# Ordering of the low-part split of the normalised input in the single-head attention layers

A Trainium2 kernel in raw Bass, reviewed for correctness before it was run.

## The reference

~~~python
import numpy as np
import jax
import jax.numpy as jnp
def _softmax(x, axis=-1):
    return jax.nn.softmax(x, axis=axis)
def _gelu(x):
    return jax.nn.gelu(x, approximate=True)
def _silu(x):
    return jax.nn.silu(x)
def _sigmoid(x):
    return jax.nn.sigmoid(x)
def _layernorm(x, axis=-1, eps=1e-05):
    m = jnp.mean(x, axis=axis, keepdims=True)
    v = jnp.var(x, axis=axis, keepdims=True)
    return (x - m) / jnp.sqrt(v + eps)
def _scatter_add(tgt, idx, src, axis=0):
    return tgt.at[idx].add(src)
def _segment_sum(src, seg, n):
    return jax.ops.segment_sum(src, seg, n)
kernel_name = 'mk_conv_seq_d4_conv_nchw512_r2_e73aa4'
def setup_inputs(seed: int=0):
    np.random.seed(seed)
    _w = jnp.asarray
    def _rec_inputs():
        import jax
        import jax.numpy as jnp
        _gk = jax.random.key(seed)
        x = 7.22e-05 + 1 * jax.random.normal(jax.random.fold_in(_gk, 1), (4, 256, 32, 32), jnp.float32)
        return x
    x = _rec_inputs()
    def _L0_conv_setup():
        import jax, jax.numpy as jnp
        import numpy as np
        B, C, H, W = (4, 256, 32, 32)
        C8 = C // 8
        EPS = 1e-05
        key = jax.random.key(seed)
        ks = jax.random.split(key, 8)
        s_in = 1.0 / np.sqrt(C)
        return {'x': jax.random.normal(ks[0], (B, C, H, W), jnp.float32), 'Wq': jax.random.normal(ks[1], (C8, C), jnp.float32) * s_in, 'bq': jnp.zeros((C8,), jnp.float32), 'Wk': jax.random.normal(ks[2], (C8, C), jnp.float32) * s_in, 'bk': jnp.zeros((C8,), jnp.float32), 'Wv': jax.random.normal(ks[3], (C, C), jnp.float32) * s_in, 'bv': jnp.zeros((C,), jnp.float32), 'gamma': jnp.asarray(0.1, jnp.float32), 'bn_w': jnp.ones((C,), jnp.float32), 'bn_b': jnp.zeros((C,), jnp.float32)}
    _L0_conv_all = _L0_conv_setup()
    _L0_conv_in = {k: v for k, v in _L0_conv_all.items() if k in ('Wq', 'bq', 'Wk', 'bk', 'Wv', 'bv', 'gamma', 'bn_w', 'bn_b')}
    del _L0_conv_all
    def _L1_conv_setup():
        import jax, jax.numpy as jnp
        import numpy as np
        import math
        C = 256
        G = 32
        EPS = 1e-05
        def _group_norm(x, gamma, beta):
            b, c, h, w = x.shape
            xg = x.reshape(b, G, c // G * h * w)
            mu = jnp.mean(xg, axis=-1, keepdims=True)
            var = jnp.var(xg, axis=-1, keepdims=True)
            xn = ((xg - mu) / jnp.sqrt(var + EPS)).reshape(b, c, h, w)
            return xn * gamma[None, :, None, None] + beta[None, :, None, None]
        key = jax.random.key(seed)
        ks = jax.random.split(key, 7)
        B, H, W = (16, 32, 32)
        x = jax.random.normal(ks[0], (B, C, H, W), dtype=jnp.float32)
        gamma = jnp.ones((C,), dtype=jnp.float32)
        beta = jnp.zeros((C,), dtype=jnp.float32)
        fan = 1.0 / math.sqrt(C)
        qkv_w = jax.random.uniform(ks[1], (3 * C, C), minval=-fan, maxval=fan, dtype=jnp.float32)
        qkv_b = jax.random.uniform(ks[2], (3 * C,), minval=-fan, maxval=fan, dtype=jnp.float32)
        proj_w = jax.random.uniform(ks[3], (C, C), minval=-fan, maxval=fan, dtype=jnp.float32)
        proj_b = jax.random.uniform(ks[4], (C,), minval=-fan, maxval=fan, dtype=jnp.float32)
        return {'x': x, 'gamma': gamma, 'beta': beta, 'qkv_w': qkv_w, 'qkv_b': qkv_b, 'proj_w': proj_w, 'proj_b': proj_b}
    _L1_conv_all = _L1_conv_setup()
    _L1_conv_in = {k: v for k, v in _L1_conv_all.items() if k in ('gamma', 'beta', 'qkv_w', 'qkv_b', 'proj_w', 'proj_b')}
    del _L1_conv_all
    def _L2_conv_setup():
        import jax, jax.numpy as jnp
        import numpy as np
        import math
        C = 256
        N_HEADS = 8
        N_GROUPS = 32
        EPS = 1e-05
        key = jax.random.key(seed)
        k1, k2, k3 = jax.random.split(key, 3)
        B, H, W = (4, 48, 48)
        x = jax.random.normal(k1, (B, C, H, W), dtype=jnp.float32)
        gn_w = jnp.ones((C,), jnp.float32)
        gn_b = jnp.zeros((C,), jnp.float32)
        qkv_w = jax.random.normal(k2, (3 * C, C), jnp.float32) * (1.0 / math.sqrt(C))
        qkv_b = jnp.zeros((3 * C,), jnp.float32)
        proj_w = jax.random.normal(k3, (C, C), jnp.float32) * (1.0 / math.sqrt(C))
        proj_b = jnp.zeros((C,), jnp.float32)
        return {'x': x, 'gn_w': gn_w, 'gn_b': gn_b, 'qkv_w': qkv_w, 'qkv_b': qkv_b, 'proj_w': proj_w, 'proj_b': proj_b}
    _L2_conv_all = _L2_conv_setup()
    _L2_conv_in = {k: v for k, v in _L2_conv_all.items() if k in ('gn_w', 'gn_b', 'qkv_w', 'qkv_b', 'proj_w', 'proj_b')}
    del _L2_conv_all
    def _L3_conv_setup():
        import jax, jax.numpy as jnp
        import numpy as np
        GROUPS = 32
        N_HEADS = 8
        EPS = 1e-05
        key = jax.random.key(seed)
        ks = jax.random.split(key, 4)
        B, C, H, W = (8, 256, 32, 32)
        x = jax.random.normal(ks[0], (B, C, H, W), dtype=jnp.float32)
        norm_scale = jnp.ones((C,), jnp.float32)
        norm_bias = jnp.zeros((C,), jnp.float32)
        qkv_w = jax.random.normal(ks[1], (3 * C, C), jnp.float32) * C ** (-0.5)
        qkv_b = jnp.zeros((3 * C,), jnp.float32)
        proj_w = jax.random.normal(ks[2], (C, C), jnp.float32) * C ** (-0.5)
        proj_b = jnp.zeros((C,), jnp.float32)
        return {'x': x, 'norm_scale': norm_scale, 'norm_bias': norm_bias, 'qkv_w': qkv_w, 'qkv_b': qkv_b, 'proj_w': proj_w, 'proj_b': proj_b}
    _L3_conv_all = _L3_conv_setup()
    _L3_conv_in = {k: v for k, v in _L3_conv_all.items() if k in ('norm_scale', 'norm_bias', 'qkv_w', 'qkv_b', 'proj_w', 'proj_b')}
    del _L3_conv_all
    return {'x': x, 'L0_conv_Wq': _L0_conv_in['Wq'], 'L0_conv_bq': _L0_conv_in['bq'], 'L0_conv_Wk': _L0_conv_in['Wk'], 'L0_conv_bk': _L0_conv_in['bk'], 'L0_conv_Wv': _L0_conv_in['Wv'], 'L0_conv_bv': _L0_conv_in['bv'], 'L0_conv_gamma': _L0_conv_in['gamma'], 'L0_conv_bn_w': _L0_conv_in['bn_w'], 'L0_conv_bn_b': _L0_conv_in['bn_b'], 'L1_conv_gamma': _L1_conv_in['gamma'], 'L1_conv_beta': _L1_conv_in['beta'], 'L1_conv_qkv_w': _L1_conv_in['qkv_w'], 'L1_conv_qkv_b': _L1_conv_in['qkv_b'], 'L1_conv_proj_w': _L1_conv_in['proj_w'], 'L1_conv_proj_b': _L1_conv_in['proj_b'], 'L2_conv_gn_w': _L2_conv_in['gn_w'], 'L2_conv_gn_b': _L2_conv_in['gn_b'], 'L2_conv_qkv_w': _L2_conv_in['qkv_w'], 'L2_conv_qkv_b': _L2_conv_in['qkv_b'], 'L2_conv_proj_w': _L2_conv_in['proj_w'], 'L2_conv_proj_b': _L2_conv_in['proj_b'], 'L3_conv_norm_scale': _L3_conv_in['norm_scale'], 'L3_conv_norm_bias': _L3_conv_in['norm_bias'], 'L3_conv_qkv_w': _L3_conv_in['qkv_w'], 'L3_conv_qkv_b': _L3_conv_in['qkv_b'], 'L3_conv_proj_w': _L3_conv_in['proj_w'], 'L3_conv_proj_b': _L3_conv_in['proj_b']}
def reference(x, L0_conv_Wq, L0_conv_bq, L0_conv_Wk, L0_conv_bk, L0_conv_Wv, L0_conv_bv, L0_conv_gamma, L0_conv_bn_w, L0_conv_bn_b, L1_conv_gamma, L1_conv_beta, L1_conv_qkv_w, L1_conv_qkv_b, L1_conv_proj_w, L1_conv_proj_b, L2_conv_gn_w, L2_conv_gn_b, L2_conv_qkv_w, L2_conv_qkv_b, L2_conv_proj_w, L2_conv_proj_b, L3_conv_norm_scale, L3_conv_norm_bias, L3_conv_qkv_w, L3_conv_qkv_b, L3_conv_proj_w, L3_conv_proj_b):
    import jax
    import jax.numpy as jnp
    def _L0_conv_ref(x, Wq, bq, Wk, bk, Wv, bv, gamma, bn_w, bn_b):
        import jax, jax.numpy as jnp
        import numpy as np
        B, C, H, W = (4, 256, 32, 32)
        C8 = C // 8
        EPS = 1e-05
        b, c, h, w = x.shape
        n = h * w
        xf = x.reshape(b, c, n)
        q = jnp.einsum('kc,bcn->bkn', Wq, xf) + bq[None, :, None]
        k = jnp.einsum('kc,bcn->bkn', Wk, xf) + bk[None, :, None]
        v = jnp.einsum('dc,bcn->bdn', Wv, xf) + bv[None, :, None]
        energy = jnp.einsum('bki,bkj->bij', q, k)
        attn = jax.nn.softmax(energy, axis=-1)
        out = jnp.einsum('bcj,bij->bci', v, attn).reshape(b, c, h, w)
        out = gamma * out + x
        mean = jnp.mean(out, axis=(0, 2, 3), keepdims=True)
        var = jnp.var(out, axis=(0, 2, 3), keepdims=True)
        out = (out - mean) * jax.lax.rsqrt(var + EPS)
        out = out * bn_w[None, :, None, None] + bn_b[None, :, None, None]
        return out
    def _L1_conv_ref(x, gamma, beta, qkv_w, qkv_b, proj_w, proj_b):
        import jax, jax.numpy as jnp
        import numpy as np
        import math
        C = 256
        G = 32
        EPS = 1e-05
        def _group_norm(x, gamma, beta):
            b, c, h, w = x.shape
            xg = x.reshape(b, G, c // G * h * w)
            mu = jnp.mean(xg, axis=-1, keepdims=True)
            var = jnp.var(xg, axis=-1, keepdims=True)
            xn = ((xg - mu) / jnp.sqrt(var + EPS)).reshape(b, c, h, w)
            return xn * gamma[None, :, None, None] + beta[None, :, None, None]
        b, c, h, w = x.shape
        hn = _group_norm(x, gamma, beta)
        qkv = jnp.einsum('bchw,oc->bohw', hn, qkv_w) + qkv_b[None, :, None, None]
        q, k, v = jnp.split(qkv, 3, axis=1)
        q = q.reshape(b, c, h * w).transpose(0, 2, 1)
        k = k.reshape(b, c, h * w).transpose(0, 2, 1)
        v = v.reshape(b, c, h * w).transpose(0, 2, 1)
        scale = 1.0 / math.sqrt(c)
        attn = jax.nn.softmax(jnp.einsum('bnc,bmc->bnm', q, k) * scale, axis=-1)
        out = jnp.einsum('bnm,bmc->bnc', attn, v)
        out = out.transpose(0, 2, 1).reshape(b, c, h, w)
        out = jnp.einsum('bchw,oc->bohw', out, proj_w) + proj_b[None, :, None, None]
        return x + out
    def _L2_conv_ref(x, gn_w, gn_b, qkv_w, qkv_b, proj_w, proj_b):
        import jax, jax.numpy as jnp
        import numpy as np
        import math
        C = 256
        N_HEADS = 8
        N_GROUPS = 32
        EPS = 1e-05
        b, c, h, w = x.shape
        T = h * w
        xf = x.reshape(b, c, T)
        xg = xf.reshape(b, N_GROUPS, c // N_GROUPS, T)
        mean = xg.mean(axis=(2, 3), keepdims=True)
        var = xg.var(axis=(2, 3), keepdims=True)
        xn = (xg - mean) * jax.lax.rsqrt(var + EPS)
        xn = xn.reshape(b, c, T) * gn_w[None, :, None] + gn_b[None, :, None]
        qkv = jnp.einsum('oc,bct->bot', qkv_w, xn) + qkv_b[None, :, None]
        ch = c // N_HEADS
        qkv = qkv.reshape(b * N_HEADS, 3 * ch, T)
        q, k, v = jnp.split(qkv, 3, axis=1)
        scale = 1.0 / math.sqrt(math.sqrt(ch))
        weight = jnp.einsum('bct,bcs->bts', q * scale, k * scale)
        weight = jax.nn.softmax(weight.astype(jnp.float32), axis=-1).astype(qkv.dtype)
        a = jnp.einsum('bts,bcs->bct', weight, v).reshape(b, c, T)
        hout = jnp.einsum('oc,bct->bot', proj_w, a) + proj_b[None, :, None]
        return (xn + hout).reshape(b, c, h, w)
    def _L3_conv_ref(x, norm_scale, norm_bias, qkv_w, qkv_b, proj_w, proj_b):
        import jax, jax.numpy as jnp
        import numpy as np
        GROUPS = 32
        N_HEADS = 8
        EPS = 1e-05
        B, C, H, W = x.shape
        T = H * W
        xf = x.reshape(B, C, T)
        xg = xf.astype(jnp.float32).reshape(B, GROUPS, C // GROUPS, T)
        mean = xg.mean(axis=(2, 3), keepdims=True)
        var = xg.var(axis=(2, 3), keepdims=True)
        xn = ((xg - mean) * jax.lax.rsqrt(var + EPS)).reshape(B, C, T)
        xn = (xn * norm_scale[:, None] + norm_bias[:, None]).astype(x.dtype)
        qkv = jnp.einsum('oc,bct->bot', qkv_w, xn) + qkv_b[:, None]
        ch = C // N_HEADS
        qkv_h = qkv.reshape(B * N_HEADS, 3 * ch, T)
        q, k, v = (qkv_h[:, :ch], qkv_h[:, ch:2 * ch], qkv_h[:, 2 * ch:])
        scale = ch ** (-0.25)
        weight = jnp.einsum('bct,bcs->bts', q * scale, k * scale)
        weight = jax.nn.softmax(weight.astype(jnp.float32), axis=-1).astype(qkv.dtype)
        a = jnp.einsum('bts,bcs->bct', weight, v).reshape(B, C, T)
        h = jnp.einsum('oc,bct->bot', proj_w, a) + proj_b[:, None]
        return (xf + h).reshape(B, C, H, W)
    def _gn(v, G=32, eps=1e-05):
        B_, C_, H_, W_ = v.shape
        g = v.reshape(B_, G, C_ // G, H_, W_)
        m = jnp.mean(g, axis=(2, 3, 4), keepdims=True)
        s = jnp.var(g, axis=(2, 3, 4), keepdims=True)
        return ((g - m) / jnp.sqrt(s + eps)).reshape(v.shape)
    def _ln_c(v, eps=1e-06):
        m = jnp.mean(v, axis=1, keepdims=True)
        s = jnp.var(v, axis=1, keepdims=True)
        return (v - m) / jnp.sqrt(s + eps)
    def _ln_t(v, eps=1e-05):
        m = jnp.mean(v, axis=-1, keepdims=True)
        s = jnp.var(v, axis=-1, keepdims=True)
        return (v - m) / jnp.sqrt(s + eps)
    def _to_tokens(v):
        B_, C_, H_, W_ = v.shape
        return v.reshape(B_, C_, H_ * W_).transpose(0, 2, 1)
    def _from_tokens(t, like):
        B_, C_, H_, W_ = like.shape
        return t.transpose(0, 2, 1).reshape(B_, C_, H_, W_)
    x = _L0_conv_ref(x, L0_conv_Wq, L0_conv_bq, L0_conv_Wk, L0_conv_bk, L0_conv_Wv, L0_conv_bv, L0_conv_gamma, L0_conv_bn_w, L0_conv_bn_b)
    x = _L1_conv_ref(x, L1_conv_gamma, L1_conv_beta, L1_conv_qkv_w, L1_conv_qkv_b, L1_conv_proj_w, L1_conv_proj_b)
    x = _L2_conv_ref(x, L2_conv_gn_w, L2_conv_gn_b, L2_conv_qkv_w, L2_conv_qkv_b, L2_conv_proj_w, L2_conv_proj_b)
    x = _L3_conv_ref(x, L3_conv_norm_scale, L3_conv_norm_bias, L3_conv_qkv_w, L3_conv_qkv_b, L3_conv_proj_w, L3_conv_proj_b)
    return x
_drawn_inputs = setup_inputs
def setup_inputs(seed=0):
    import zlib
    import numpy as np
    out = dict(_drawn_inputs(seed))
    spreads = {'L0_conv_bq': (0.0, 0.491),
     'L0_conv_bk': (0.0, 0.8),
     'L0_conv_bv': (0.0, 0.8),
     'L0_conv_bn_w': (1.0, 0.2),
     'L0_conv_bn_b': (0.0, 0.1),
     'L1_conv_gamma': (1.0, 0.6),
     'L1_conv_beta': (0.0, 0.1),
     'L2_conv_gn_w': (1.0, 0.2),
     'L2_conv_gn_b': (0.0, 0.1),
     'L2_conv_qkv_b': (0.0, 0.1),
     'L2_conv_proj_b': (0.0, 0.1),
     'L3_conv_norm_scale': (1.0, 0.2),
     'L3_conv_norm_bias': (0.0, 0.1),
     'L3_conv_qkv_b': (0.0, 0.1),
     'L3_conv_proj_b': (0.0, 0.1)}
    factors = {}
    for name, (base, spread) in spreads.items():
        noise = np.random.default_rng([zlib.crc32(name.encode()), seed]).standard_normal(out[name].shape)
        drawn = base * np.exp(spread * noise) if base else spread * noise
        out[name] = jnp.asarray(drawn.astype(out[name].dtype))
    for name, factor in factors.items():
        out[name] = (out[name] * factor).astype(out[name].dtype)
    return out
~~~

## The kernel before

This version failed with a data race:

~~~text
RaceCondition: Single-core race (core 0)
READ(XN) without proper synchronization with prior op WRITE(XN) which is DVE instruction #186, but this READ is only synchronized with DVE instructions through #185.
Prior Instruction I-3593 : DVE TensorScalarPtr out=[dt.float32@XN_set:[[2048, 128], [1, 1024]]] in=[dt.float32@X_set:[[8192, 128], [1, 1024]], dt.float32@SCB_set:[[16, 128], [1, 1]], dt.float32@SCB_set+1:[[16, 128], [1, 1]]] op0=AluOpType.mult reverse0=False op1=AluOpType.add reverse1=False apply_transpose=False is_tensor_scalar_addr=False is_scalar_tensor_tensor=False is_tensor_tensor_scan=False negate_second_output=False  update:S[xn_done_1]++1
Current Instruction I-3596 : DVE TensorTensor wait:S[xh_done_1]>=1 out=[dt.float32r@XL_set:[[2048, 128], [1, 1024]]] in=[dt.float32@XN_set:[[2048, 128], [1, 1024]], dt.float32@XH_set:[[2048, 128], [1, 1024]]] op=AluOpType.subtract  update:S[xl_done_1]++1
~~~

Parts that the change does not touch are left out, as marked.

~~~python
from contextlib import ExitStack
import concourse.bass as bass
from concourse import mybir
ALU = mybir.AluOpType
ACT = mybir.ActivationFunctionType
AX = mybir.AxisListType
F32 = mybir.dt.float32
F32R = mybir.dt.float32r
BF16 = mybir.dt.bfloat16
B, C, N = 4, 256, 1024
PART = 128
CT = C // PART
NT = N // PART
HALF = N // 2
HEADS, CH = 8, 32
QUADH = 4
GROUPS = HEADS // QUADH
K0 = C // 8
STACK = 3 * CH
EPS = 1e-5
STEPS = 2 * NT * QUADH
DIRECT = 2
ADDS = NT - DIRECT - 1
STACK_DMAS = 6
PC = {"gamma0": 0, "bnw": 1, "bnb": 3, "bqk0": 5}
# ... lines 26 to 29 left out
NPAR = PC["bv0"] + 2
def attention_stack(nc, x, w0, w1, w2, w3, wp1, wp2, wp3, par_d, ident_d, gmat_d, out):
    with ExitStack() as ctx:
        def sb(name, shape, dt=F32, scope=ctx):
            return scope.enter_context(nc.sbuf_tensor(name, shape, dt))
        def sem(name):
            return ctx.enter_context(nc.semaphore(name))
        X = sb("X", [PART, B, CT, N])
        PAR = sb("PAR", [PART, NPAR])
# ... lines 39 to 41 left out
        VAR = sb("VAR", [PART, CT])
        RSTD = sb("RSTD", [PART, CT])
        MH = sb("MH", [PART, B * CT])
        MV = sb("MV", [PART, CT, 2])
        TMP = sb("TMP", [PART, CT])
        BNS = sb("BNS", [PART, CT, B * 2, 6])
        psD = ctx.enter_context(nc.psum_tensor("psD", [PART, 2, N], F32))
        psA = ctx.enter_context(nc.psum_tensor("psA", [PART, 2, HALF], F32))
        psO = ctx.enter_context(nc.psum_tensor("psO", [PART, 2, HALF], F32))
# ... lines 51 to 67 left out
        def single_heads():
            with ExitStack() as stage:
                XH = sb("XH", [PART, CT, N], F32R, stage)
                XL = sb("XL", [PART, CT, N], F32R, stage)
                XN = sb("XN", [PART, CT * N], F32, stage)
                KH = sb("KH", [PART, 2, N], F32R, stage)
                KL = sb("KL", [PART, 2, N], F32R, stage)
                QH = sb("QH", [PART, 2, N], F32R, stage)
                QL = sb("QL", [PART, 2, N], F32R, stage)
                VH = sb("VH", [PART, NT, C], F32R, stage)
                VL = sb("VL", [PART, NT, C], F32R, stage)
                PR = sb("P", [PART, 2, N], F32, stage)
                PTH = sb("PTH", [PART, 2, NT, HALF], F32R, stage)
                PTL = sb("PTL", [PART, 2, NT, HALF], F32R, stage)
                AH = sb("AH", [PART, CT, HALF], F32R, stage)
                AL = sb("AL", [PART, CT, HALF], F32R, stage)
                WH = sb("WH", [PART, CT, 3 * C], F32R, stage)
                WL = sb("WL", [PART, CT, 3 * C], F32R, stage)
                WPH = sb("WPH", [PART, CT, C], F32R, stage)
                WPL = sb("WPL", [PART, CT, C], F32R, stage)
                NM = sb("NM", [PART, 4], F32, stage)
                SS = sb("SS", [PART, 4], F32, stage)
                RS = sb("RS", [PART, 4], F32, stage)
                GBV = sb("GBV", [PART, CT], F32, stage)
                BNF = sb("BNF", [PART, CT, 2], F32, stage)
                MB = sb("MB", [PART, CT, B, 2], F32, stage)
                GSB = sb("GSB", [PART, CT, B, 2], F32, stage)
                VRB = sb("VRB", [PART, CT, B], F32, stage)
                RGB = sb("RGB", [PART, CT, B], F32, stage)
                SCB = sb("SCB", [PART, CT, B, 2], F32, stage)
# ... lines 98 to 107 left out
                def one_head(layer):
# ... lines 109 to 111 left out
                    NQK = 4 if L1 else 1
# ... lines 113 to 118 left out
                    av_full, a_high, av_free = sem("av_full" + n), sem("a_high" + n), sem("av_free" + n)
                    xn_done, xh_done, xl_done = sem("xn_done" + n), sem("xh_done" + n), sem("xl_done" + n)
                    bn_done = sem("batch_normed" + n)
                    stacked, shifted = sem("stacked" + n), sem("x_shifted" + n)
# ... lines 123 to 149 left out
                    with nc.Block() as block:
# ... lines 151 to 188 left out
                                tile = slice(i * PART, (i + 1) * PART)
                                if i == 0:
                                    if L1:
                                        e.wait_ge(unit_low, lows["k", NQK - 1, b])
                                    else:
                                        e.wait_ge(stacked, 16 * STACK_DMAS * (b + 1))
                                for h in range(2):
                                    mv = slice(h * HALF, (h + 1) * HALF)
                                    if L1:
                                        terms = [(qq[:, t, tile], kk[:, t, mv])
                                                 for qq, kk in ((QH, KH), (QH, KL), (QL, KH)) for t in range(CT)]
                                    else:
                                        terms = [(QH[0:STACK, b % 2, tile], KH[0:STACK, b % 2, mv])]
                                    mm = split_products(e, psD[:, slot, mv], terms)
                                mm.then_inc(unit_full, 1)
                            def transposes(i, b):
                                g = NT * b + i
                                e.wait_ge(normed, g + 1)
                                wait(e, t_low, g)
                                for s in range(NT):
                                    mm = e.transpose(psT[:, s * PART:(s + 1) * PART],
                                                     PR[:, i % 2, s * PART:(s + 1) * PART], ident[:, :])
                                mm.then_inc(t_full, 1)
                            def weigh(b, h, part):
                                t, first = part // 2, part % 2 * (NT // 2)
                                if part == 0:
                                    e.wait_ge(t_low, NT * b + 4 * h + 4)
                                    if h == 0:
                                        e.wait_ge(unit_low, lows["v", 1, b])
                                if first == 0:
                                    wait(e, av_free, CT * (2 * b + h - 1) + t + 1)
                                for s in range(first, first + NT // 2):
                                    cols = slice(t * PART, (t + 1) * PART)
                                    for k, (vv, pp) in enumerate(((VH, PTH), (VH, PTL), (VL, PTH))):
                                        mm = e.matmul(psO[:, t, :], vv[:, s, cols], pp[:, h, s, :],
                                                      start=(s == k == 0), stop=(s == NT - 1 and k == 2))
                                if first:
                                    mm.then_inc(av_full, 1)
                            def project_out(h, b):
                                slot = slot_taken(("p", h, b))
                                e.wait_ge(av_free, CT * (2 * b + h + 1))
                                if b == h == 0:
                                    e.wait_ge(wp_low, 1)
                                for o in range(CT):
                                    cols = slice(o * PART, (o + 1) * PART)
                                    mm = split_products(e, psD[:, slot, o * HALF:(o + 1) * HALF],
                                                        [(ww[:, t, cols], aa[:, t, :])
                                                         for ww, aa in ((WPH, AH), (WPL, AH), (WPH, AL)) for t in range(CT)])
                                mm.then_inc(unit_full, 1)
                            if L1:
                                e.wait_ge(gn_sums, 1)
                                e.matmul(psO[:, 0, 0:CT * B * 2], gmat[:, :], GSB[:, :, :, :].rearrange("p t b k -> p (t b k)"),
                                         start=True, stop=True).then_inc(gn_full, 1)
                            else:
                                e.wait_ge(s_const, 48)
                            for i in range(NQK):
                                project(i, 0)
                            scores(0, 0)
                            scores(1, 0)
                            for b in range(B):
                                more = b + 1 < B
                                for i in range(NT):
                                    if i < 6:
                                        scores(i + 2, b)
                                    transposes(i, b)
                                    if not L1 and i == 5 and more:
                                        project(0, b + 1)
                                    if L1 and i == 6 and more:
                                        project(2, b + 1)
                                        project(3, b + 1)
                                    if i >= 4:
                                        weigh(b, 0, i - 4)
                                    elif b:
                                        weigh(b - 1, 1, i)
                                    if L1 and i == 5 and more:
                                        project(0, b + 1)
                                        project(1, b + 1)
                                    if i == 3:
                                        values(0, b)
                                        values(1, b)
                                    if i >= 6 and more:
                                        scores(i - 6, b + 1)
                                    if L1 and b and i in (0, 4):
                                        project_out(i // 4, b - 1)
                            weigh(B - 1, 1, 0)
                            weigh(B - 1, 1, 1)
                            if L1:
                                project_out(0, B - 1)
                            weigh(B - 1, 1, 2)
                            weigh(B - 1, 1, 3)
                            if L1:
                                project_out(1, B - 1)
                        @block.vector
                        def _(e):
                            def low(i, b):
                                u = ("k", i, b)
                                e.wait_ge(unit_high, highs[u])
                                p = PART if L1 else 2 * K0
                                hi, lo = k_terms(i) if L1 else (KL[0:p, 0, :], QL[0:p, 0, :])
                                bias = par("bqk1", 4)[:, i:i + 1] if L1 else par("bqk0", 1, p)
                                e.scalar_tensor_tensor(out=lo, in0=psD[0:p, index[u] % 2, :], scalar=bias, in1=hi.bitcast(F32),
                                                       op0=ALU.add, op1=ALU.subtract).then_inc(unit_low, 1)
                            def values_low(i, b):
                                u = ("v", i, b)
                                e.wait_ge(unit_high, highs[u])
                                tiles = slice(i * (NT // 2), (i + 1) * (NT // 2))
                                e.tensor_tensor(VL[:, tiles, :].rearrange("p t c -> p (t c)"), psD[:, index[u] % 2, :],
                                                VH[:, tiles, :].rearrange("p t c -> p (t c)").bitcast(F32),
                                                ALU.subtract).then_inc(unit_low, 1)
                            def row_max(i, b):
                                u = ("s", i, b)
                                e.wait_ge(unit_full, index[u] + 1)
                                g = NT * b + i
                                e.tensor_reduce(NM[:, g % 4:g % 4 + 1], psD[:, index[u] % 2, :], AX.X, ALU.max,
                                                negate=True).then_inc(max_done, 1)
                            def invert(i, b):
                                g = NT * b + i
                                e.wait_ge(exp_done, g + 1)
                                wait(e, normed, g - 3)
                                e.reciprocal(RS[:, g % 4:g % 4 + 1], SS[:, g % 4:g % 4 + 1]).then_inc(sum_inv, 1)
                            def transposed_low(i, b):
                                g = NT * b + i
                                e.wait_ge(t_high, g + 1)
                                cols = slice(i % 4 * PART, (i % 4 + 1) * PART)
                                e.tensor_tensor(PTL[:, i // 4, :, cols], psT.rearrange("p (s t) -> p s t", s=NT),
                                                PTH[:, i // 4, :, cols].bitcast(F32), ALU.subtract).then_inc(t_low, 1)
                            def attended(b, h, c):
                                mv = slice(h * HALF, (h + 1) * HALF)
                                if L1:
                                    e.wait_ge(a_high, CT * (2 * b + h) + c + 1)
                                    e.scalar_tensor_tensor(out=AL[:, c, :], in0=psO[:, c, :], scalar=par("bv1", 2)[:, c:c + 1],
                                                           in1=AH[:, c, :].bitcast(F32), op0=ALU.add,
                                                           op1=ALU.subtract).then_inc(av_free, 1)
                                    return
                                e.wait_ge(av_full, CT * (2 * b + h) + c + 1)
                                e.wait_ge(shifted, CT * (b + 1))
                                e.scalar_tensor_tensor(out=X[:, b, c, mv], in0=psO[:, c, :], scalar=par("gamma0"),
                                                       in1=X[:, b, c, mv], op0=ALU.mult, op1=ALU.add).then_inc(av_free, 1)
                                e.drain()
                                e.bn_stats(BNS[:, c, 2 * b + h, :], X[:, b, c, mv])
                                if h:
                                    e.drain()
                                    e.bn_aggr(MB[:, c, b, :], BNS[:, c, 2 * b:2 * b + 2, :].rearrange("p a b -> p (a b)"))
                            def residual(h, b):
                                u = ("p", h, b)
                                e.wait_ge(unit_full, index[u] + 1)
                                mv = slice(h * HALF, (h + 1) * HALF)
                                for o in range(CT):
                                    last = e.scalar_tensor_tensor(out=X[:, b, o, mv], in0=psD[:, index[u] % 2, o * HALF:(o + 1) * HALF],
                                                                  scalar=par("bp1", 2)[:, o:o + 1], in1=X[:, b, o, mv],
                                                                  op0=ALU.add, op1=ALU.add)
                                last.then_inc(unit_low, 1)
                            def input_low(b):
                                for t in range(CT):
                                    e.wait_ge(xh_done, CT * b + t + 1)
                                    src = XN[:, t * N:(t + 1) * N] if L1 else X[:, b, t, :]
                                    e.tensor_tensor(XL[:, t, :], src, XH[:, t, :].bitcast(F32), ALU.subtract).then_inc(xl_done, 1)
                            def normalise(b):
                                for t in range(CT):
                                    e.tensor_scalar(X[:, b, t, :], X[:, b, t, :], BNF[:, t, 0:1], BNF[:, t, 1:2],
                                                    ALU.mult, ALU.add).then_inc(bn_done, 1)
                                e.drain()
                                wait(e, xl_done, CT * b)
                                for t in range(CT):
                                    e.tensor_scalar(XN[:, t * N:(t + 1) * N], X[:, b, t, :], SCB[:, t, b, 0:1], SCB[:, t, b, 1:2],
                                                    ALU.mult, ALU.add).then_inc(xn_done, 1)
                            def norm_factors():
                                for t in range(CT):
                                    e.bn_aggr(MV[:, t, :], BNS[:, t].rearrange("p a b -> p (a b)"))
                                e.drain()
                                e.tensor_scalar(VAR[:, :], MV[:, :, 1], EPS, None, ALU.add).then_inc(bn_var, 1)
                                e.wait_ge(bn_rstd, 1)
                                e.tensor_tensor(BNF[:, :, 0], RSTD[:, :], par("bnw", 2), ALU.mult)
                                e.drain()
                                e.tensor_tensor(TMP[:, :], MV[:, :, 0], BNF[:, :, 0], ALU.mult)
                                e.drain()
                                e.tensor_tensor(BNF[:, :, 1], par("bnb", 2), TMP[:, :], ALU.subtract)
                                e.drain()
                                for t in range(CT):
                                    e.tensor_scalar(GSB[:, t, :, 0], MB[:, t, :, 0], BNF[:, t, 0:1], BNF[:, t, 1:2],
                                                    ALU.mult, ALU.add)
                                    e.tensor_scalar(GSB[:, t, :, 1], MB[:, t, :, 1], BNF[:, t, 0:1], BNF[:, t, 0:1],
                                                    ALU.mult, ALU.mult)
                                e.drain()
                                e.tensor_tensor(VRB[:, :, :], GSB[:, :, :, 0], GSB[:, :, :, 0], ALU.mult)
                                e.drain()
                                e.tensor_tensor(GSB[:, :, :, 1], GSB[:, :, :, 1], VRB[:, :, :], ALU.add).then_inc(gn_sums, 1)
                                e.wait_ge(gn_full, 1)
                                e.tensor_copy(GSB[:, :, :, :].rearrange("p t b k -> p (t b k)"), psO[:, 0, 0:CT * B * 2])
                                e.drain()
                                e.tensor_tensor(VRB[:, :, :], GSB[:, :, :, 0], GSB[:, :, :, 0], ALU.mult)
                                e.drain()
                                e.tensor_tensor(VRB[:, :, :], GSB[:, :, :, 1], VRB[:, :, :], ALU.subtract)
                                e.drain()
                                e.tensor_scalar(VRB[:, :, :], VRB[:, :, :], EPS, None, ALU.add).then_inc(gn_var, 1)
                                e.wait_ge(gn_rstd, 1)
                                for t in range(CT):
                                    e.tensor_scalar(SCB[:, t, :, 0], RGB[:, t, :], par("gw1", 2)[:, t:t + 1], None, ALU.mult)
                                e.drain()
                                e.tensor_tensor(VRB[:, :, :], GSB[:, :, :, 0], SCB[:, :, :, 0], ALU.mult)
                                e.drain()
                                for t in range(CT):
                                    e.tensor_scalar(SCB[:, t, :, 1], VRB[:, t, :], -1.0, par("gb1", 2)[:, t:t + 1],
                                                    ALU.mult, ALU.add)
                                e.drain()
                            if L1:
                                norm_factors()
                                normalise(0)
                            else:
                                e.memset(ones[:, :], 1.0).then_inc(s_memset, 1)
                                e.memset(MH[:, :], -0.5).then_inc(s_memset, 1)
                                e.wait_ge(w_loaded[0], 16)
                                e.tensor_copy(WH[:, :, 0:wide], raw(0)).then_inc(w_high[0], 1)
                                e.wait_ge(w_high[0], 1)
                                e.tensor_tensor(WL[:, :, 0:wide], raw(0), WH[:, :, 0:wide].bitcast(F32),
                                                ALU.subtract).then_inc(w_low[0], 1)
                                e.wait_ge(s_const, 48)
                                e.tensor_scalar(GBV[:, :], par("bv0", 2), par("gamma0"), None, ALU.mult).then_inc(s_memset, 1)
                                e.tensor_scalar(par("bqk1", 4)[:, 2:4], par("bqk1", 4)[:, 2:4], C ** -0.5, None,
                                                ALU.mult).then_inc(s_memset, 1)
                            input_low(0)
                            for i in range(NQK):
                                low(i, 0)
                            row_max(0, 0)
                            row_max(1, 0)
                            invert(0, 0)
                            for b in range(B):
                                more = b + 1 < B
                                for i in range(NT):
                                    if i < 7:
                                        invert(i + 1, b)
                                    elif more:
                                        invert(0, b + 1)
                                    if i == 6:
                                        attended(b, 0, 0)
                                    elif b and i % 2 == 0:
                                        attended(b - 1, (i + 2) // 4, (i + 2) // 2 % 2)
                                    if L1 and b and i in (1, 5):
                                        residual(i // 4, b - 1)
                                    if i < 6:
                                        row_max(i + 2, b)
                                    transposed_low(i, b)
                                    if i == 3:
                                        values_low(0, b)
                                        values_low(1, b)
                                    if L1 and i == 4 and more:
                                        normalise(b + 1)
                                    if not L1 and i == 4 and more:
                                        input_low(b + 1)
                                    if more and i == 5:
                                        for k in range(min(2, NQK)):
                                            low(k, b + 1)
                                    if more and i == 6:
                                        for k in range(2, NQK):
                                            low(k, b + 1)
                                    if more and i >= 6:
                                        row_max(i - 6, b + 1)
                            attended(B - 1, 0, 1)
                            if L1:
                                residual(0, B - 1)
                            attended(B - 1, 1, 0)
                            attended(B - 1, 1, 1)
                            if L1:
                                residual(1, B - 1)
                            e.drain()
                        @block.scalar
                        def _(e):
                            def input_high(b):
                                for t in range(CT):
                                    if b and t == 0:
                                        e.wait_ge(unit_full, index["v", 1, b - 1] + 1)
                                    if L1:
                                        e.wait_ge(bn_done, CT * b + t + 1)
                                        e.activation(XH[:, t, :], X[:, b, t, :], ACT.Identity, scale=SCB[:, t, b, 0:1],
                                                     bias=SCB[:, t, b, 1:2]).then_inc(xh_done, 1)
                                    else:
                                        e.wait_ge(x_loaded[b], 16)
                                        e.activation(XH[:, t, :], X[:, b, t, :], ACT.Copy).then_inc(xh_done, 1)
                            def high(i, b):
                                u = ("k", i, b)
                                e.wait_ge(unit_full, index[u] + 1)
                                p = PART if L1 else 2 * K0
                                if not L1:
                                    wait(e, stacked, 16 * STACK_DMAS * b)
                                hi = k_terms(i)[0] if L1 else KL[0:p, 0, :]
                                bias = par("bqk1", 4)[:, i:i + 1] if L1 else par("bqk0", 1, p)
                                e.activation(hi, psD[0:p, index[u] % 2, :], ACT.Identity, bias=bias).then_inc(unit_high, 1)
                            def values_high(i, b):
                                u = ("v", i, b)
                                e.wait_ge(unit_full, index[u] + 1)
                                tiles = slice(i * (NT // 2), (i + 1) * (NT // 2))
                                e.activation(VH[:, tiles, :].rearrange("p t c -> p (t c)"), psD[:, index[u] % 2, :],
                                             ACT.Copy).then_inc(unit_high, 1)
                            def exponent(i, b):
                                g = NT * b + i
                                e.wait_ge(max_done, g + 1)
                                wait(e, t_full, g - 1)
                                e.activation(PR[:, i % 2, :], psD[:, index["s", i, b] % 2, :], ACT.Exp, bias=NM[:, g % 4:g % 4 + 1],
                                             accum_out=SS[:, g % 4:g % 4 + 1]).then_inc(exp_done, 1)
                            def transposed_high(i, b):
                                g = NT * b + i
                                e.wait_ge(t_full, g + 1)
                                cols = slice(i % 4 * PART, (i % 4 + 1) * PART)
                                e.activation(PTH[:, i // 4, :, cols], psT.rearrange("p (s t) -> p s t", s=NT),
                                             ACT.Copy).then_inc(t_high, 1)
                            def attended_high(b, h, c):
                                e.wait_ge(av_full, CT * (2 * b + h) + c + 1)
                                if (b or h) and c == 0:
                                    e.wait_ge(unit_full, index["p", 1 - h, b - 1 + h] + 1)
                                e.activation(AH[:, c, :], psO[:, c, :], ACT.Identity,
                                             bias=par("bv1", 2)[:, c:c + 1]).then_inc(a_high, 1)
# ... lines 500 to 534 left out
                        def _(e):
                            def input_low(b):
                                for t in range(CT):
                                    e.wait_ge(xh_done, CT * b + t + 1)
                                    e.wait_ge(xn_done, CT * b + t + 1)
                                    e.tensor_tensor(XL[:, t, :], XN[:, t * N:(t + 1) * N], XH[:, t, :].bitcast(F32),
                                                    ALU.subtract).then_inc(xl_done, 1)
# ... lines 542 to 618 left out
        ROUNDS = 2 * B
        NGRP = ROUNDS * GROUPS
        M_AT = (5.5, 58)
        HOLES = [[(35, 39)], [(12, 13.5), (35, 39)]]
        XN_AT = 12
        HALVES_AT = {"v": (0, 1), "w": (3.5, 5), "K": (28, 29.3), "Q": (30.6, 31.9), "p": (14.5, 17.5, 20.5, 23.5)}
        BANKS = 4
# ... lines 626 to 648 left out
        UNITS = [side_units(0, True), side_units(1, True), side_units(0, False), side_units(1, False)]
        BASE = {"all": [sum(len(u) for u in UNITS[:i]) for i in range(5)]}
        for _e in ("scalar", "vector"):
            BASE[_e] = [sum(taken(u, len(u), _e) for u in UNITS[:i]) for i in range(5)]
        LOOP = {k: v[4] - v[2] for k, v in BASE.items()}
        TAIL = {k: v[2] + LOOP[k] * (ROUNDS - 1) for k, v in BASE.items()}
# ... lines 655 to 662 left out
        WEIGH = [("av", 0, 13), ("av", 1, 13), ("av", 2, 18), ("av", 3, 18), ("av", 4, 26), ("av", 5, 26),
                 ("av", 6, 30), ("sum", 6, 30), ("av", 7, 34), ("sum", 7, 34), ("pa", NT, 35)]
        LAST_PIECES = [("av", j) for j in range(NT - DIRECT)] + [("sum", j) for j in range(NT - DIRECT, NT - 1)] + [("pa", NT)]
        assert [j for kind, j, _ in WEIGH if kind == "sum"] == list(range(NT - DIRECT, NT))
        HALF_STEPS = STEPS // 2
        TAKE_AT = 35.9
# ... lines 669 to 685 left out
        def eight_heads_in(stage):
            XH = sb("XH_8", [PART, CT, N], F32R, stage)
            XL = sb("XL_8", [PART, CT, N], F32R, stage)
            SH = sb("SH", [PART, 2, N], F32, stage)
            SL = sb("SL", [PART, 2, N], F32, stage)
            KS = sb("KS", [PART, 2, QUADH, N], F32R, stage)
            QS = sb("QS", [PART, 2, QUADH, N], F32R, stage)
            V = sb("V", [PART, GROUPS, NT, PART], F32, stage)
            PR = sb("PR", [PART, 4, QUADH * HALF], F32, stage)
            PA = sb("PA", [PART, QUADH * HALF], F32, stage)
            A = sb("A", [PART, CT, N], F32, stage)
            WH = sb("WH_8", [PART, CT, 3 * C], F32R, stage)
            WL = sb("WL_8", [PART, CT, 3 * C], F32R, stage)
            WP = sb("WP", [PART, CT, C], F32, stage)
            VT = sb("VT", [PART, N], F32, stage)
            MX = sb("MX", [PART, 32], F32, stage)
            MROW = sb("MROW", [32, PART], F32R, stage)
            BST = sb("BST", [PART, CT, 2, 6], F32, stage)
            GST = sb("GST", [PART, CT, 2], F32, stage)
            SC = sb("SC", [PART, CT, 2], F32, stage)
            MXH = BNS[:, :, :, :].rearrange("p a b c -> p (a b c)")[:, 0:2 * 32].rearrange("p (h q t) -> p h q t", h=2, q=QUADH)
# ... lines 707 to 741 left out
            mean_done, stat_done, factors_done = sem("means_done" + n), sem("stat_done" + n), sem("factors_done" + n)
            xn_done, xh_done, xl_done = sem("xn_done" + n), sem("xh_done" + n), sem("xl_done" + n)
            high_done, low_done, row_dma = sem("qk_high" + n), sem("qk_low" + n), sem("max_row_filled" + n)
            stack_dma = [sem(f"stack_filled{n}_head{q}") for q in range(QUADH)]
# ... lines 746 to 752 left out
            with nc.Block() as block:
# ... lines 754 to 858 left out
                def _(e):
# ... lines 860 to 897 left out
                    def phase(P, p, G, g, place, r, layers, proj=None, norm=None, norm_b=None):
# ... lines 899 to 908 left out
                        for _, _, k, what in sorted(events):
# ... lines 910 to 915 left out
                            elif what == "stats":
                                wait(e, xn_done, CT * norm)
                                norm_statistics(e, batch(norm_b)).then_inc(mean_done, 1)
                            else:
# ... lines 920 to 927 left out
                def _(e):
# ... lines 929 to 935 left out
                    def run(what, k, place, r, G, g, norm, norm_b, layers):
                        if what == "x":
                            c, xb = k, batch(norm_b)[:, k, :]
                            xn, sc = xb if layers[2] == 2 else SL[:, c, :], SC[:, c, :]
                            e.activation(XH[:, c, :], xb, ACT.Identity, scale=sc[:, 0:1], bias=sc[:, 1:2]).then_inc(xh_done, 1)
                            e.activation(xn, xb, ACT.Identity, scale=sc[:, 0:1], bias=sc[:, 1:2]).then_inc(xn_done, 1)
                            return
                        u, _, i = UNITS[place][k]
# ... lines 944 to 962 left out
                    def phase(P, p, G, g, place, r, layers, proj=None, norm=None, norm_b=None):
# ... lines 964 to 980 left out
                        for s in range(STEPS):
                            J = s // QUADH
# ... lines 983 to 1000 left out
                def _(e):
# ... lines 1002 to 1024 left out
                    def input_low(norm, norm_b, layer):
                        xb = batch(norm_b)
                        for c in range(CT):
                            e.wait_ge(xh_done, CT * norm + c + 1)
                            e.wait_ge(xn_done, CT * norm + c + 1)
                            e.tensor_tensor(XL[:, c, :], xb[:, c, :] if layer == 2 else SL[:, c, :],
                                            XH[:, c, :].bitcast(F32), ALU.subtract).then_inc(xl_done, 1)
# ... lines 1032 to 1035 left out
                    def phase(P, p, G, g, place, r, layers, proj=None, norm=None, norm_b=None):
# ... lines 1037 to 1044 left out
                        for h in range(2):
                            for j in range(1, ADDS + 1):
                                J = h * NT + j
# ... lines 1048 to 1133 left out
def kernel(**inputs):
# ... lines 1135 to 1138 left out
    args = [nc.dram_tensor(k, a.shape, mybir.dt.from_np(a.dtype), kind="ExternalInput").ap() for k, a in arrays.items()]
    args.append(nc.dram_tensor("out", (B, C, N), F32, kind="ExternalOutput").ap())
# ... lines 1141 to 1144 left out
~~~

## The change

The single-head stage splits each normalised input into a float32r high part `XH` and a low part `XL`, so that three float32r products recover near-fp32 accuracy. In the second layer ScalarE computes `XH` straight from `X` with the group-norm scale and bias, while VectorE writes the fp32 normalised value `XN`. `XL` is then `XN - XH`. The edit makes VectorE's own `input_low` wait on `xn_done` as well as `xh_done` in that layer, as the second `input_low` in the same stage already does.

~~~diff
--- before.py
+++ after.py
@@ -340,8 +340,10 @@
                                 last.then_inc(unit_low, 1)
                             def input_low(b):
                                 for t in range(CT):
                                     e.wait_ge(xh_done, CT * b + t + 1)
+                                    if L1:
+                                        e.wait_ge(xn_done, CT * b + t + 1)
                                     src = XN[:, t * N:(t + 1) * N] if L1 else X[:, b, t, :]
                                     e.tensor_tensor(XL[:, t, :], src, XH[:, t, :].bitcast(F32), ALU.subtract).then_inc(xl_done, 1)
                             def normalise(b):
                                 for t in range(CT):
~~~

## The check

The check is the build for the chip, then a run in the instruction-level simulator with its race detector on. The run must end, and the outputs must be finite and agree with the reference within bounds. The ways it can end:

A. it passes
B. a data race: two accesses to the same memory (SBUF, PSUM or DRAM) that nothing orders, a PSUM bank conflict among them
C. a semaphore race: a wait that different increments can meet, or an increment or clear that is not ordered with a wait and can change what the wait sees
D. deadlock or hang: instructions wait on each other for ever, whether the build finds the cycle, the simulator stops, or the run times out
E. NaN or inf turns up in an output or on the way
F. wrong values: finite, but they differ from the reference by more than the check allows
G. a read of memory that was never written or still holds another tile's data, or an access out of bounds
H. the build refuses the kernel: no space, an operand or instruction that the hardware rules do not allow, or a check of the builder such as low-precision accumulation
I. the chip stops the program with an error

## The review, before the run

**The reported pair.** `normalise(0)` writes `XN` on VectorE, and `input_low(0)` reads it on the same engine. Before the edit the only wait was `xh_done`. ScalarE raises that after `bn_done`, which covers the in-place write of `X` but not the later write of `XN`. The VectorE page of the Trainium skill says that program order does not make a same-engine read-after-write safe and that a semaphore does.

The new `e.wait_ge(xn_done, CT * b + t + 1)` asks for 1 at t=0 and 2 at t=1. `normalise(0)` raises `xn_done` once per t in the same order, and each half `XN[:, t * N:(t + 1) * N]` matches its count. Both reads are covered.

**Hang from the new wait.** Both increments precede the wait in VectorE's program: `normalise(0)`, then `input_low(0)`. For b=0, `wait(e, xl_done, CT * b)` asks for zero. In the first layer `normalise` never runs, but `if L1:` keeps the wait out, so VectorE's per-batch `input_low(b + 1)` there is unchanged.

**`xn_done` as a semaphore.** In the shown code only VectorE raises it in this stage, to 8 over four batches. The other `input_low` waits for `CT * b + t + 1`, which is 3 to 8 for b=1..3. No second source can satisfy a wait.

**`xl_done` with two producers.** VectorE supplies 1 and 2, and the other engine supplies 3 onward. That engine's first subtract needs `xn_done` at 3, which comes from `normalise(1)`, after `xl_done` has reached 2. The increments are therefore ordered. This assumes the other engine's loop starts at b=1, in lines not shown.

**Reuse of `XN`.** `normalise(b)` waits `xl_done >= CT*b` before overwriting: 2, 4 and 6. Those counts mean both halves of the previous batch were read.

**Reuse of `XH` and `XL`.** `input_high(b)` waits for `unit_full` of `("v", 1, b - 1)`, which follows the `k` projections of that batch. `XL` is overwritten only after `xh_done` of the new batch, so it inherits that order.

**`X`.** The batch-norm write is followed by `e.drain()` before the `XN` read. ScalarE waits for `bn_done`. `residual` waits for the projection of the same batch, far downstream of both reads.

**Factors.** `BNF`, `GSB`, `VRB` and `SCB` steps have drains or semaphore waits between dependent operations. The earlier run had already passed these, as it stopped at the first `XL` subtract of this layer.

**PSUM.** The group-sum matmul writes `psO[:, 0, 0:CT * B * 2]` under `gn_full`, and VectorE waits for it before copying. The edit adds no PSUM access.

**Numerics.** ScalarE's affine and VectorE's multiply-then-add may round differently by about one fp32 unit. The subtract stores that difference in `XL`, so `XH + XL` still follows `XN`. The edit changes no value in any correct schedule.

**Build.** No tile, shape or dtype changes. Two waits before one operation already appear elsewhere, such as `av_full` then `shifted`.

**Least trusted place.** The rest of this layer and both eight-head layers lie after the earlier stopping point. In the eight-head code ScalarE writes `XH` first and `xn` second, so `xh_done` no longer implies that `xn` is written.

The visible reader there waits for both: `e.wait_ge(xh_done, ...)`, then `e.wait_ge(xn_done, ...)`. `norm_statistics` waits on `xn_done`, the later signal, before new factors can replace `SC`. The later residual on `xb` should be ordered through `xl_done` and the projections.

For layer 3 `xn` goes into `SL`, which by its name and shape also looks like the staging buffer for low parts. The waits that free `SL` and `XH` before `run("x", ...)` are not shown. A second race there is the main remaining risk, followed by accuracy across four layers.

Chances: A 79%, B 11%, C 2%, D 2%, E 1%, F 3%, G 1%, H 1%, I 0%.

Forecast: A.

## The result

The version passed the check. It also gave the right result on a Trainium2 chip.

## Why

The earlier run decides the main point. Its race report names a write of `XN` and the read in `input_low`, both on VectorE. Each tensor operand starts at offset zero (`X_set`, `XN_set`, `XH_set`, `XL_set`), the two scalars are `SCB_set` and `SCB_set+1`, and the read waits for `xh_done_1>=1`. That fits only batch 0 with t=0 in the second layer. The edit is the only difference, and the new version passes.

**Why `xh_done` was not enough.** ScalarE raises it from `input_high`, which waits for `bn_done` and then reads `X` and `SCB`. It never reads `XN`, so its signal carries nothing about the `XN` write. The report says the same: the read is synchronised through DVE instruction #185, and the write is #186. The VectorE page of the Trainium skill says that issue order alone does not make such a read safe: a VectorE instruction that directly follows another with no semaphore between them can read stale data from it. The page also reports that one intervening VectorE instruction removed the staleness in its tests. Here the t=1 write of `XN` stands between the reported pair, and the detector still refuses the read.

**What orders the pair now.** `normalise(0)` raises `xn_done` once per half. The line `e.wait_ge(xn_done, CT * b + t + 1)` asks for 1 at t=0 and 2 at t=1. Each subtract therefore waits at least for the write of its own half of `XN`. Dropping the `+ 1` would leave the t=0 read with a wait for zero, and so with the reported race (not run).

**Why the wait always ends.** In the second layer VectorE calls `input_low` only as `input_low(0)`, directly after `normalise(0)`. Both increments stand before the wait in the same program. In the first layer no `normalise` runs, so nothing shown raises that layer's `xn_done`. The guard `if L1:` keeps the wait out there. Without the guard VectorE would stop at its first `input_low` (not run).

**Overwriting `XN`.** From batch 1 on, `normalise(b)` runs `wait(e, xl_done, CT * b)` before it writes. Counts of 2, 4 and 6 mean that both halves of the previous batch have been read. The first 2 come from VectorE itself. The later ones come from the second `input_low`, which already waited for both `xh_done` and `xn_done`.

**Overwriting `XH` and `XL`.** `input_high` waits for `unit_full` of `("v", 1, b - 1)`. In TensorE's program that unit comes after the key and query projections of the same batch, which by their role also read these buffers (their bodies are left out). `XL` follows `XH` through `xh_done`.

**In-place `X`.** The `e.drain()` after the batch-norm writes stands between them and the `XN` writes that read `X`. The race report does not complain about that pair, and neither does the passing run.

**The numbers.** `XH` is made from `X` on ScalarE and `XN` from `X` on VectorE. A small rounding difference between the two goes into `XL`, because `XL` is the difference `XN - XH`. This is read from the code; the passes show only that the total stays inside the bounds.

**What is not settled.** A drain in place of the semaphore wait was not run here, though the detector accepted drains for other same-engine pairs, such as the in-place `X` writes and the `XN` writes that read them. The order that frees `SL` and `XH_8` in the eight-head layers lies in lines left out. The pass shows that it held, but not by which line.

## On a chip

A clean simulator run leaves open the chip's own timing and rounding, though here the chip result was right too. One correct chip run does not by itself prove an ordering; that rests on the VectorE page of the Trainium skill, which measures stale reads between consecutive VectorE instructions as a chip effect and a semaphore as one remedy, and on the wait in the code. The version before the edit is not shown on a chip.

## The review in hindsight

The forecast was right. The step that decided it was matching the counts: "asks for 1 at t=0 and 2 at t=1", against two increments that stand earlier in VectorE's own program. It also saw that the first layer never raises `xn_done` and that the guard keeps the wait out of it, which closes the hang.

Its argument that `xh_done` "covers the in-place write of `X` but not the later write of `XN`" agrees with the tool's #185 against #186.

The 11% on a second race was placed mainly on the eight-head layers, where the freeing waits for `SL` and `XH_8` are left out. That was a fair reserve, and the visible reader there did wait for both signals. No step in the review needs correcting.

## What to carry to other kernels

When one engine writes a buffer and later reads it, do not take program order or a neighbouring semaphore as the order between them. Follow the semaphore back to its producer and ask whether its increment is made by, or ordered after, the completion of this very write. When adding a wait to a helper that several layers share, check which layers raise the semaphore, keep the wait out of those that do not, and match the count to each trip.
